# A change to a kernel

A Trainium2 kernel in raw Bass. Each change is traced through the code before it is run; then its result is given, and at the end why.

## The inputs

From the reference program:

~~~python
kernel_name = 'mk_gps_d2_gnn_r32_91c959'
~~~

The reference program's inputs, by name, type and shape:

~~~text
x: float32 [625, 256]
src: int32 [20625]
dst: int32 [20625]
edge_type_8: int32 [20625]
edge_weight1: float32 [20625, 1]
L0_gnn_basis: float32 [4, 256, 256]
L0_gnn_comp: float32 [8, 4]
L0_gnn_loop_weight: float32 [256, 256]
L0_gnn_bias_param: float32 [256]
L0_mix_Wq: float32 [256, 256]
L0_mix_bq: float32 [256]
L0_mix_Wk: float32 [256, 256]
L0_mix_bk: float32 [256]
L0_mix_Wv: float32 [256, 256]
L0_mix_bv: float32 [256]
L0_mix_Wo: float32 [256, 256]
L0_mix_bo: float32 [256]
L0_mix_W1: float32 [256, 1024]
L0_mix_b1: float32 [1024]
L0_mix_W2: float32 [1024, 256]
L0_mix_b2: float32 [256]
L0_mix_ln1_g: float32 [256]
L0_mix_ln1_b: float32 [256]
L0_mix_ln2_g: float32 [256]
L0_mix_ln2_b: float32 [256]
L0_ffn_Wr: float32 [256, 8]
L0_ffn_br: float32 [8]
L0_ffn_ln_g: float32 [8, 256]
L0_ffn_ln_b: float32 [8, 256]
L0_ffn_W1: float32 [8, 256, 1024]
L0_ffn_b1: float32 [8, 1024]
L0_ffn_W2: float32 [8, 1024, 256]
L0_ffn_b2: float32 [8, 256]
L1_gnn_W_bases: float32 [256, 128]
L1_gnn_W_comb: float32 [256, 96]
L1_gnn_b_comb: float32 [96]
L1_gnn_conv_bias: float32 [256]
L1_gnn_gn_weight: float32 [256]
L1_gnn_gn_bias: float32 [256]
L1_gnn_gn_mean_scale: float32 [256]
L1_mix_W_qk: float32 [2, 256, 256]
L1_mix_b_qk: float32 [2, 256]
L1_mix_W_v: float32 [256, 256]
L1_mix_b_v: float32 [256]
L1_mix_gamma: float32 [256]
L1_mix_beta: float32 [256]
L1_ffn_Wr: float32 [256, 64]
L1_ffn_br: float32 [64]
L1_ffn_W1: float32 [64, 256, 512]
L1_ffn_b1: float32 [64, 512]
L1_ffn_W2: float32 [64, 512, 256]
L1_ffn_b2: float32 [64, 256]
~~~

## The kernel

This version passes the check below. Parts that the changes do not touch are left out, as marked.

~~~python
from contextlib import ExitStack
import concourse.bass as bass
from concourse import mybir
F32 = mybir.dt.float32
BF16 = mybir.dt.bfloat16
I32 = mybir.dt.int32
U32 = mybir.dt.uint32
F16 = mybir.dt.float16
ALU = mybir.AluOpType
ACT = mybir.ActivationFunctionType
AX = mybir.AxisListType
N = 625
TP = 125
NT = N // TP
D = 256
KD = D // 128
NP = N + 1
HN = NP // 2
E = 20625
EP = 125
EC = E // EP
R0 = 8
NB0 = 4
DFF = 1024
E0, H0 = 8, 1024
E1, H1 = 64, 512
DB = 128
NH, NK, FH = 8, 12, 32
CAP = 64
NBLK = E0 + (2 * N - E0) // 128
NFULL = 14
SPARE = E1 * CAP
GC = 3
EG = EC // GC
WIN = 16
NW = -(-N // WIN)
NPAD = NW * WIN
KC = 3 * NB0 + 1
# ... lines 39 to 44 stand in the diff
NMB = -(-E // MB)
NDB = -(-NMB // 2)
# ... lines 47 to 55 left out
class Chain:
    def __init__(self, eng, sem):
        self.eng, self.sem, self.n, self.off = eng, sem, 0, None
    def mark(self, ins):
        self.n += 1
        ins.then_inc(self.sem, 1)
    def wait(self):
        self.eng.wait_ge(self.sem, self.n if self.off is None else self.off + self.n)
    def done(self, ins):
        self.mark(ins)
        self.wait()
    def enter(self, i, k):
        self.off, self.k, self.n0 = i * k, k, self.n
    def leave(self, count):
        assert self.n - self.n0 == self.k, (self.n - self.n0, self.k)
        self.n, self.off = self.n0 + self.k * count, None
def gps_kernel(nc, a):
    with ExitStack() as ctx:
        def sb(name, shape, dt=F32):
            return ctx.enter_context(nc.sbuf_tensor(name, shape, dt))
        def sem(name):
            return ctx.enter_context(nc.semaphore(name))
        ps = ctx.enter_context(nc.psum_tensor("ps", [128, 8, 512], F32))
        iota_f = sb("iota_f", [128, 128])
        iota16 = sb("iota16", [128, NPAD], F16)
        ident = sb("ident", [128, 128])
# ... lines 82 to 85 left out
        srcf = sb("srcf", [EP, EC])
        dstf = sb("dstf", [EP, EC])
        dstw = sb("dstw", [EP, EC])
        winlow = sb("winlow", [1, EG], I32)
        wide = sb("wide", [1, 1], I32)
        srcs = sb("srcs", [128, E // 128], I32)
        unsorted = sb("unsorted", [EP, 1])
# ... lines 93 to 112 left out
        basis = arena[:, 0:NB0 * KD * D].rearrange("p (b c d) -> p b c d", b=NB0, c=KD)
        adj5 = arena[0:TP, 6144:6144 + 5 * NT * NPAD].rearrange("p (k t n) -> p k t n", k=5, t=NT)
# ... lines 115 to 123 left out
        w1 = arena[:, 2048:2048 + KD * DFF].rearrange("p (c h) -> p c h", c=KD)
        w2 = arena[:, 2048 + KD * DFF:2048 + 2 * KD * DFF].rearrange("p (c d) -> p c d", c=DFF // 128)
# ... lines 126 to 129 left out
        x = sb("x", [TP, NT, D])
        xn = sb("xn", [TP, NT, D])
# ... lines 132 to 138 stand in the diff
        maskb = stage[:, :].bitcast(BF16)[:, 0:NT * N].rearrange("p (t n) -> p t n", t=NT)
        big = sb("big", [128, 8, NP])
        qphi = sb("qphi", [128, KD, NP])
        kphi_all = sb("kphi", [128, NT, D])
# ... lines 143 to 146 left out
        ksbd = sb("ksbd", [128, KD, 128])
        tmpf = sb("tmpf", [128, NP])
# ... lines 149 to 165 stand in the diff
        dinv = sb("dinv", [TP, NT])
        max5 = sb("max5", [128, 5])
        held = sb("held", [128, 1])
# ... lines 169 to 178 left out
        get = sb("get", [TP, 2, NT], U32)
# ... lines 180 to 182 left out
        flat = big[:, :, :].rearrange("p a b -> p (a b)")
# ... lines 184 to 186 left out
        aflag = held_rows[0:EP, 1500:1583].bitcast(BF16)[:, 0:EC]
        srcpm = held_rows[0:EP, 1584:1584 + EC].bitcast(I32)
        dpm = held_rows[0:EP, 1752:1752 + EC].bitcast(I32)
        dnx = held_rows[0:EP, 1920:1920 + EC].bitcast(I32)
        dcmp = held_rows[0:EP, 2088:2088 + EC]
        src16 = held_rows[0:EP, 2256:2339].bitcast(F16)[:, 0:EC]
        span = held_rows[:, 2340:2344].rearrange("p (h k) -> p h k", h=2)
        glow, ghigh, gover = (held_rows[0:1, 2344 + k * EG:2344 + (k + 1) * EG] for k in range(3))
        raw128 = held_rows[:, 2512:2768].bitcast(I32).rearrange("p (h e) -> p h e", h=2)
        row128 = held_rows[:, 2768:3024].rearrange("p (h e) -> p h e", h=2)
# ... lines 197 to 203 left out
        ohs = flat[0:EP, 1296:1296 + GC * NPAD].bitcast(BF16).rearrange("p (s u n) -> p s u n", s=2, u=GC)
        weighted = flat[0:EP, 3216:3216 + GC * KC * WIN].bitcast(BF16).rearrange("p (s u k n) -> p s u k n", s=2, u=GC,
                                                                                k=KC)
# ... lines 207 to 214 stand in the diff
        arep = late[:, 1024:1792].bitcast(BF16).rearrange("p (s n) -> p s n", s=3)
        runs = late[:, 1792:2816].rearrange("p (s n) -> p s n", s=2)
# ... lines 217 to 235 left out
        zerow = zerob[:, :].bitcast(F32).unsqueeze(1)
# ... lines 237 to 252 left out
        xs = nc.dram_tensor("xs", [SPARE + 2 * N, D], F32, kind="Internal")
        fys = nc.dram_tensor("fys", [NBLK * 128, D], F32, kind="Internal")
# ... lines 255 to 258 left out
        ld_basis = sem("ld_basis")
        ld_w, ld_lw = sem("ld_w"), sem("ld_lw")
        consts_ready = sem("consts_ready")
        dchain, achain, pchain = sem("dve_step"), sem("act_step"), sem("pool_step")
        ld_lists, ld_comp, ld_qkv, ld_wo = sem("ld_lists"), sem("ld_comp"), sem("ld_qkv"), sem("ld_wo")
        types_ready, types_mm, types_out = sem("types_ready"), sem("types_mm"), sem("types_out")
# ... lines 265 to 270 stand in the diff
        wide_out = sem("wide_out")
        acc_zero, flushed, slow_step = sem("acc_zero"), sem("flushed"), sem("slow_step")
        e_oh, e_used, sums_out = sem("e_oh"), sem("e_used"), sem("sums_out")
        p_mm, p_out = sem("p_mm"), sem("p_out")
        lists_ready, lists_stored, ends_got = sem("lists_ready"), sem("lists_stored"), sem("ends_got")
# ... lines 276 to 288 left out
        m_mm, m_out, m_pre, m_exp = sem("m_mm"), sem("m_out"), sem("m_pre"), sem("m_exp")
        m_relu = sem("m_relu")
# ... lines 291 to 305 left out
        xs_zero, put_ready, xs_put = sem("xs_zero"), sem("put_ready"), sem("xs_put")
# ... lines 307 to 320 left out
        def row(name, parts=TP):
            return rows[0:parts, ROWS.index(name), :]
# ... lines 323 to 327 left out
        n_w = 7
# ... lines 329 to 376 left out
        def _(sp):
# ... lines 378 to 417 left out
            sp.wait_ge(lists_ready, 2)
            sp.dma_start(src_list.ap().rearrange("(p c) -> p c", p=EP), src16[:, :]).then_inc(lists_stored, 16)
# ... lines 420 to 423 left out
            sp.dma_start(basis[:, :, :, :], a["L0_gnn_basis"].rearrange("b (c p) d -> p b c d", p=128)
                         ).then_inc(ld_basis, 16)
            sp.dma_start(wo[:, :, :], chunked(a["L0_mix_Wo"])).then_inc(ld_wo, 16)
# ... lines 427 to 433 stand in the diff
                             (wr1[:, :, :], chunked(a["L1_ffn_Wr"])),
                             (wbc[:, :, 0:DB], chunked(a["L1_gnn_W_bases"])),
                             (wbc[:, :, DB:], chunked(a["L1_gnn_W_comb"])),
                             (b2e1[:, :], a["L1_ffn_b2"])):
                sp.dma_start(dst, src).then_inc(ld_w, 16)
            sp.wait_ge(m_mm, 7)
# ... lines 440 to 522 left out
        def _(pool):
# ... lines 524 to 529 left out
            pool.tensor_copy(identb[:, :], ident[:, :]).then_inc(consts_ready, 1)
# ... lines 531 to 539 left out
            step.done(pool.memset(sameunit[:, :], 1.0))
            step.done(pool.affine_select(out=sameunit[:, :], in_=sameunit[:, :], compare_op=ALU.is_ge, fill=0.0,
# ... lines 542 to 548 stand in the diff
                    for t in range(NT):
                        pool.indirect_dma_start(xs.ap(), bass.IndirectOffsetOnAxis(ap=put[:, k, t:t + 1], axis=0),
                                                xn[:, t, :], None).then_inc(xs_put, 16)
# ... lines 552 to 557 left out
            pool.wait_ge(xs_zero, 16 * 5)
            dispatch(0)
            for q in range(2):
                pool.wait_ge(fy_stored[q], 16 * ((NFULL + 1 - q) // 2))
            def rest():
                for q in range(2):
                    pool.wait_ge(fy_stored[q], 16 * ((NBLK + 1 - q) // 2))
# ... lines 565 to 598 left out
        def _(pe):
# ... lines 600 to 610 left out
            def turned():
                pe.wait_ge(tr_copied, ntr[0])
# ... lines 613 to 631 left out
            pe.matmul(ps[0:EP, 3, 0:EG], ones[0:1, 0:EP], glow, start=True, stop=True).then_inc(ed_mm, 1)
            pe.wait_ge(comp_ready, 1)
            pe.wait_ge(types_out, 3)
            for q in range((NCU + 1) // 2):
                if q >= 3:
                    pe.wait_ge(coef_out, q - 2)
                for u in range(2 * q, min(2 * q + 2, NCU)):
# ... lines 639 to 649 stand in the diff
                nm[0] += 1
                m.then_inc(m_mm, 1)
            def feature_half(out, w, src, j, hf):
                for k in range(KD):
                    m = pe.matmul(out, w[:, k, j * 128:(j + 1) * 128], src[:, k, hf * HN:(hf + 1) * HN],
                                  start=(k == 0), stop=(k == KD - 1))
                return m
            def feature_major(w, src, j, b0):
# ... lines 658 to 665 stand in the diff
                    for k in range(KD):
                        m = pe.matmul(ps[0:TP, 6 + t // 2 % 2, (t % 2) * D:(t % 2 + 1) * D],
                                      xnT[:, k, t * TP:(t + 1) * TP], loopw[:, k, :], start=(k == 0),
                                      stop=(k == KD - 1))
                m.then_inc(adj_mm, 1)
            def turn_vectors():
                pe.wait_ge(ld_vec, 16 * n_vec)
                pe.wait_ge(sums_out, 2)
# ... lines 674 to 679 left out
            def queries(j):
                if j:
                    pe.wait_ge(m_out, 1)
                else:
                    turned()
                product(feature_major(wq, xnT, j, 6))
            def keys_values(t):
                pe.wait_ge(m_out, max(2, t + 1))
                for k in range(KD):
                    m = pe.matmul(ps[0:TP, 6 + t % 2, :], xnT[:, k, t * TP:(t + 1) * TP], wkv[:, k, :],
                                  start=(k == 0), stop=(k == KD - 1))
                product(m)
            def key_value_sums():
                pe.wait_ge(m_out, 7)
# ... lines 694 to 698 left out
            def attend(i):
                j, hf = i // 2, i % 2
                pe.wait_ge(m_out, 8 + i)
                pe.matmul(ps[:, 6, 0:HN], ksbd[:, j, :], qphi[:, j, hf * HN:(hf + 1) * HN], start=True, stop=True)
                product(pe.matmul(ps[:, 7, 0:HN], kvbd[:, j, :], qphi[:, j, hf * HN:(hf + 1) * HN],
                                  start=True, stop=True))
            def attended(t):
                pe.wait_ge(ld_wo, 16)
                pe.wait_ge(m_out, 12 if t < 2 else 12 + t - 1)
                for k in range(KD):
                    m = pe.matmul(ps[0:TP, 6 + t % 2, 0:D], xT2[:, k, t * TP:(t + 1) * TP], wo[:, k, :],
                                  start=(k == 0), stop=(k == KD - 1))
                product(m)
            def mixed_turn(j):
                pe.wait_ge(m_out, 17)
                pe.wait_ge(norm_ready, 2)
                turned()
                for t in range(NT):
                    m = pe.transpose(ps[:, 6 + t // 4, t % 4 * TP:(t % 4 + 1) * TP], ya[:, t, j * 128:(j + 1) * 128],
# ... lines 718 to 730 stand in the diff
            def window_sums(s, u, first):
                for t in range(NT):
                    at = s * 1536 + t * TCOL
                    m = pe.matmul(psflat[:, at:at + KC * WIN], ohs[:, s, u, t * TP:t * TP + 128],
                                  weighted[:, s, u].rearrange("p k n -> p (k n)"),
                                  start=first and t % 2 == 0, stop=False, skip_group_check=True)
                return m
            def narrow_groups():
# ... lines 739 to 750 stand in the diff
                    if w:
                        pe.wait_ge(flushed, w)
                    clear(range(3), 128)
                    with pe.Fori(0, EG) as i:
                        pe.wait_ge(e_oh, i + (w * EG + 1))
# ... lines 756 to 764 stand in the diff
                wide_groups()
                pe.nop()
            with pe.Else():
# ... lines 768 to 821 stand in the diff
                    for k in range(KD):
# ... lines 823 to 1158 left out
        def _(act):
            def sqrt_of(dst, src, count):
                act.wait_ge(var_ready, count)
                nc.scalar.activation(dst, src, ACT.Sqrt).then_inc(rstd_ready, 1)
            act.sem_inc(moe_act, 2)
# ... lines 1164 to 1170 left out
            for q in range((NCU + 1) // 2):
                act.wait_ge(coef_mm, q + 1)
# ... lines 1173 to 1209 stand in the diff
            def gates():
                moe["r"] += 1
# ... lines 1212 to 1227 left out
            def load_block(s, c):
                n_ = no(s, c, 0)
                act.dma_start(fx[:, c % 2, :], xs.ap()[bass.ds(n_ * 128, 128), :]).then_inc(fx_loaded[c % 2], 16)
# ... lines 1231 to 1324 left out
        def _(dve):
            v = nc.vector
            step = Chain(dve, dchain)
            done, mark = step.done, step.mark
            def mark_free(ins):
                ins.then_inc(mx_agg, 1)
# ... lines 1331 to 1336 stand in the diff
            ntr = [0]
            def turn(dst, b0=0):
# ... lines 1339 to 1351 left out
            def layernorm(dst, src, last=True):
                for t in range(NT):
                    mark(v.bn_stats(stats[:, t, :], src[:, t, :]))
                step.wait()
# ... lines 1356 to 1370 left out
            def all_tiles(name):
                return row(name).unsqueeze(1).to_broadcast([TP, NT, D])
            def affine(dst, g, b):
                done(tt(dst[:, :, :], dst[:, :, :], all_tiles(g), ALU.mult))
                return tt(dst[:, :, :], dst[:, :, :], all_tiles(b), ALU.add)
# ... lines 1376 to 1401 left out
            tt(compblk[:, :, :], compk[:, :].unsqueeze(1).to_broadcast([CU * R0, CU, KC]),
               sameunit[:, :].unsqueeze(2).to_broadcast([CU * R0, CU, KC]), ALU.mult).then_inc(comp_ready, 1)
            dve.wait_ge(ed_mm, 1)
            tt(types[:, :, :], ps[0:EP, 1, 0:EC].unsqueeze(2).to_broadcast([EP, EC, R0]),
               iota_f[0:EP, 0:R0].unsqueeze(1).to_broadcast([EP, EC, R0]), ALU.is_equal).then_inc(types_ready, 1)
# ... lines 1407 to 1410 left out
            done(v.tensor_reduce(ghigh, ps[0:1, 2, 256:256 + EC].rearrange("p (g u) -> p g u", u=GC), AX.X,
                                 ALU.max))
            dve.wait_ge(ed_low, 1)
# ... lines 1414 to 1440 stand in the diff
            def add_last(bank):
                return tt(x[:, 4, :], x[:, 4, :], ps[0:TP, bank, 0:D], ALU.add)
            def add_loop(part):
                dve.wait_ge(adj_mm, part + 1)
                (add_last(6) if part else add_four(6)).then_inc(sums_out, 1)
            def keep_vectors():
# ... lines 1447 to 1451 left out
                step.wait()
                dve.wait_ge(tr_copied, ntr[0])
                dve.wait_ge(sums_out, 2)
                done(tt(x[:, :, :], x[:, :, :], row("gbias").unsqueeze(1).to_broadcast([TP, NT, D]), ALU.add))
                mark(v.memset(vext[:, :, :, 128:129], 1.0))
            def queries(j):
                dve.wait_ge(m_mm, j + 1)
# ... lines 1459 to 1491 left out
            def attend(i):
                j, hf = i // 2, i % 2
                dve.wait_ge(m_mm, 9 + i)
                t3 = tmpf[:, hf * HN:(hf + 1) * HN]
                done(v.tensor_scalar(t3, ps[:, 6, 0:HN], 1e-6, None, ALU.add))
                done(v.reciprocal(t3, t3))
                tt(xT2[:, j, hf * HN:(hf + 1) * HN], ps[:, 7, 0:HN], t3, ALU.mult).then_inc(m_out, 1)
                dve.wait_ge(m_out, 9 + i)
            def attended(t):
                dve.wait_ge(m_mm, 13 + t)
                done(tt(ya[:, t, :], ps[0:TP, 6 + t % 2, 0:D], row("bo"), ALU.add))
                tt(ya[:, t, :], ya[:, t, :], xn[:, t, :], ALU.add).then_inc(m_out, 1)
            def first_norm():
                dve.wait_ge(m_out, 17)
                layernorm(ya, ya, last=False)
                affine(ya, "ln1_g", "ln1_b").then_inc(norm_ready, 1)
                nnorm[0] += 1
                dve.wait_ge(norm_ready, nnorm[0])
            def mixed_turn(j):
                ntr[0] += 1
# ... lines 1512 to 1526 stand in the diff
            def weigh_window(chain, s, cols):
                chain.done(tt(ohw[:, s], iota_f[0:EP, 0:WIN].unsqueeze(1).to_broadcast([EP, GC, WIN]),
                              cols.unsqueeze(2).to_broadcast([EP, GC, WIN]), ALU.is_equal))
            def spread_window(s, at):
                return tt(weighted[:, s], ohw[:, s].unsqueeze(2).to_broadcast([EP, GC, KC, WIN]),
                          coef[:, at, :].unsqueeze(3).to_broadcast([EP, GC, KC, WIN]), ALU.mult)
            def one_hot(s, u, col):
# ... lines 1534 to 1567 stand in the diff
                sums = psflat[0:TP, 0:NT * TCOL].rearrange("p (t n) -> p t n", t=NT)
                for w in range(NW):
                    wide_step.done(v.tensor_scalar(dstw[:, :], dstf[:, :], float(w * WIN), None, ALU.subtract))
                    with dve.Fori(0, EG) as i:
                        wide_step.enter(i, 1)
                        dve.wait_ge(e_used, i + (w * EG + 1))
                        at = bass.ds(i * GC, GC)
# ... lines 1575 to 1577 left out
                        spread_window(0, at).then_inc(e_oh, 1)
                        wide_step.leave(EG)
                    dve.wait_ge(e_used, (w + 1) * EG + 1)
                    win = slice(w * WIN, (w + 1) * WIN)
                    v.tensor_copy(adj5[:, 0:5, :, win], rows_of(sums, 0, 5)).then_inc(slow_flush, 1)
# ... lines 1583 to 1585 left out
                    dve.wait_ge(slow_flush, 3 * w + 2)
                    tt(adj5[:, 0:4, :, win], adj5[:, 0:4, :, win], rows_of(sums, 9, 13), ALU.add
# ... lines 1588 to 1620 stand in the diff
                dve.wait_ge(r_mm, r0 + 1)
                step.done(tt(lg[:, :, 0:ne], ps[0:TP, 6, 0:NT * ne].rearrange("p (t e) -> p t e", t=NT),
                             rb[0:TP, :].unsqueeze(1).to_broadcast([TP, NT, ne]), ALU.add))
                for k in range(2):
# ... lines 1625 to 1627 left out
                    step.wait()
                    for t in range(NT):
                        mark(v.max_index(i8[:, t, :], m8[:, t, :], cur[:, t, 0:ne]))
                    step.wait()
# ... lines 1632 to 1765 left out
            def one_hot(i):
                d = PE_DB[i]
                n = min(2 * MB, E - d * 2 * MB)
                dve.wait_ge(srep_loaded[i % 2], 16 * (i // 2 + 1))
                if i >= 2:
                    dve.wait_ge(msg_mm, min(2 * PE_DB[i - 2] + 2, NMB))
                for t in range(NT):
                    m = v.tensor_scalar(onehot[:, i % 2, t, 0:n], srep[:, i % 2, 0:n], nodeid[:, t:t + 1], None,
                                        ALU.is_equal)
                m.then_inc(onehot_ready, 1)
# ... lines 1776 to 1825 left out
            def queries():
                for j in range(KD):
                    dve.wait_ge(l_mm, j + 1)
                    c = VCOL["bqk"] + j
                    v.tensor_scalar(qphi[:, j, :].rearrange("p (b n) -> p b n", b=2), ps[:, 2 * j:2 * j + 2, 0:HN],
                                    vecs[:, c:c + 1], None, ALU.add).then_inc(l_out, 1)
# ... lines 1832 to 2052 left out
~~~

## The check

Each version is built for the chip and then run in the instruction-level simulator with its race detector on. The run must end, and the outputs must be finite and agree with the reference within bounds. A version can fail by a data race, a semaphore race, a deadlock, NaN or inf, wrong values, a read of memory that it has not written, or a refusal by the build. The simulator fills memory that was never written with NaN and refuses most reads of bytes that still belong to an earlier tile.

## Change 1, to the kernel above

~~~diff
--- before.py
+++ after.py
@@ -39,6 +39,8 @@
 CU = 15
 NCU = EC // CU
 TCOL = 256
+PARTS = ((0, 2), (2, 4), (4, 5))
+READY = (26, 48)
 ROWCH = (128, EC - 128)
 BIG = 2.0 ** 120
 MB = 512
@@ -132,7 +134,8 @@
         xnT = sb("xnT", [128, KD, NP])
         xT2 = sb("xT2", [128, KD, NP])
         ya = sb("ya", [TP, NT, D])
-        yb = sb("yb", [TP, NT, D])
+        yb_all = sb("yb", [128, NT, D])
+        yb = yb_all[0:TP]
         stats = sb("stats", [TP, NT, 6])
         mv = sb("mv", [TP, NT, 2])
         rstd = sb("rstd", [TP, NT])
@@ -149,17 +152,18 @@
         scr = sb("scr", [128, NP])
         tmpg = scr
         tmpr = scr[0:TP, 0:2 * D]
-        lg = sb("lg", [TP, NT, E1])
-        lg2 = sb("lg2", [TP, NT, E1])
-        m8 = sb("m8", [TP, NT, 8])
-        i8 = sb("i8", [TP, NT, 8], U32)
-        i8f = sb("i8f", [TP, NT, 8])
+        picks = sb("picks", [TP, 3 * NT * E1 + 3 * NT * 8])
+        lg, lg2, comb = (picks[:, k * NT * E1:(k + 1) * NT * E1].rearrange("p (t e) -> p t e", t=NT)
+                         for k in range(3))
+        m8, i8, i8f = (picks[:, 3 * NT * E1 + k * NT * 8:3 * NT * E1 + (k + 1) * NT * 8].rearrange(
+            "p (t e) -> p t e", t=NT) for k in range(3))
+        i8 = i8.bitcast(U32)
         gate = sb("gate", [TP, NT, 4])
-        comb = sb("comb", [TP, NT, E1])
-        combT = sb("combT", [128, N])
+        weights = sb("weights", [128, NT * NH * NK + N + 1])
+        combT = weights[:, NT * NH * NK:NT * NH * NK + N]
         bas = yb
         basT = combT
-        wgt = sb("wgt", [TP, NT, NH * NK])
+        wgt = weights[0:TP, 0:NT * NH * NK].rearrange("p (t k) -> p t k", t=NT)
         agg = big[0:TP, :, :].rearrange("p a b -> p (a b)")[:, 0:NT * 3 * DB].rearrange("p (t n) -> p t n", t=NT)
         aggmT = xT2[:, 0, 0:N]
         deg = sb("deg", [TP, NT])
@@ -207,8 +211,11 @@
         ohw = flat[0:EP, 3840:3840 + GC * WIN].bitcast(BF16).rearrange("p (s u n) -> p s u n", s=2, u=GC)
         coef = flat[0:EP, 3888:3888 + 1073].bitcast(BF16)[:, 0:EC * KC].rearrange("p (c k) -> p c k", k=KC)
         psflat = ps[:, :, :].rearrange("p b n -> p (b n)")
-        gT = [qphi[:, :, :], kphi_all[:, :, :].rearrange("p t d -> p (t d)")[:, 0:KD * NP].rearrange(
-            "p (c n) -> p c n", c=KD)]
+        sums_kept = [region[0:EP, 0:NT * KC * WIN].rearrange("p (t n) -> p t n", t=NT) for region in (picks, weights)]
+        gT = [region[:, 0:KD * 2 * TP].rearrange("p (c n) -> p c n", c=KD) for region in (tmpf, scr)]
+        hid = [region[:, j * NP:(j + 1) * NP] for region in (
+            qphi[:, :, :].rearrange("p c n -> p (c n)"), kphi_all[:, :, :].rearrange("p t d -> p (t d)"),
+            yb_all[:, :, :].rearrange("p t d -> p (t d)"), flat) for j in range(KD)]
         onehot = stage[:, :].bitcast(BF16).rearrange("p (s t n) -> p s t n", s=2, t=NT)
         late = shared[:, 8192:8192 + 4096]
         srep = late[0:TP, 0:1024].bitcast(F16).rearrange("p (s n) -> p s n", s=2)
@@ -265,6 +272,8 @@
         coef_mm, coef_out, comp_ready, unit_mask = (sem("coef_mm"), sem("coef_out"), sem("comp_ready"),
                                                     sem("unit_mask"))
         row_ready, row_mm = sem("row_ready"), sem("row_mm")
+        sums_mm, sums_out2, p_used, p_added, hid_free = (sem("sums_mm"), sem("sums_out2"), sem("p_used"),
+                                                         sem("p_added"), sem("hid_free"))
         flush_step, slow_flush = sem("flush_step"), sem("slow_flush")
         g_mm, g_out, g_used = sem("g_mm"), sem("g_out"), sem("g_used")
         edges_ready, ed_mm, ed_low, ed_out = sem("edges_ready"), sem("ed_mm"), sem("ed_low"), sem("ed_out")
@@ -427,7 +436,7 @@
             sp.wait_ge(lists_stored, 48)
             sp.wait_ge(row_mm, 1)
             sp.wait_ge(coef_out, 6)
-            sp.wait_ge(wide_out, 1)
+            sp.wait_ge(wide_out, 2)
             for dst, src in ((w1[:, :, :], chunked(a["L0_mix_W1"])),
                              (w2[:, :, :], chunked(a["L0_mix_W2"])),
                              (wr0[:, :, :], chunked(a["L0_ffn_Wr"])),
@@ -542,7 +551,32 @@
                                          base=0, pattern=[[-R0, CU]], channel_multiplier=1))
             pool.affine_select(out=sameunit[:, :], in_=sameunit[:, :], compare_op=ALU.is_ge, fill=0.0, base=R0 - 1,
                                pattern=[[R0, CU]], channel_multiplier=-1).then_inc(unit_mask, 1)
-            pool.memset(adj5[:, :, :, :], 0.0).then_inc(acc_zero, 1)
+            pool.memset(adj5[:, 3:5, :, :], 0.0).then_inc(acc_zero, 1)
+            def rows_of(g, k0, k1):
+                return sums_kept[g % 2][:, :, k0 * WIN:k1 * WIN].rearrange("p t (k n) -> p k t n", n=WIN)
+            def add_sums(g):
+                low = pool.value_load(winlow[0:1, g:g + 1], min_val=0, max_val=N - 1)
+                win = bass.ds(low, WIN)
+                pool.wait_ge(sums_out2, g + 1)
+                if g:
+                    pool.wait_ge(flushed, g)
+                pool.tensor_tensor(adj5[:, 0:5, :, win], adj5[:, 0:5, :, win], rows_of(g, 0, 5), ALU.add
+                                   ).then_inc(flush_step, 1)
+                pool.wait_ge(flush_step, 2 * g + 1)
+                pool.tensor_tensor(adj5[:, 0:4, :, win], adj5[:, 0:4, :, win], rows_of(g, 5, 9), ALU.add
+                                   ).then_inc(flush_step, 1)
+                pool.wait_ge(flush_step, 2 * g + 2)
+                pool.tensor_tensor(adj5[:, 0:4, :, win], adj5[:, 0:4, :, win], rows_of(g, 9, 13), ALU.add
+                                   ).then_inc(flushed, 1)
+            pool.wait_ge(ed_out, 2)
+            pool.wait_ge(acc_zero, 2)
+            spread = pool.value_load(wide[0:1, 0:1], min_val=0, max_val=E)
+            with pool.If(spread < 1):
+                for g in range(EG):
+                    add_sums(g)
+                pool.nop()
+            with pool.Else():
+                pool.nop()
             def dispatch(n):
                 pool.wait_ge(put_ready, n + 1)
                 for k in range(2):
@@ -639,11 +673,6 @@
                     m = pe.matmul(ps[0:EP, 5 + q % 3, (u % 2) * CU * KC:(u % 2 + 1) * CU * KC], typesT[:, u, :],
                                   compblk[:, :, :].rearrange("p c k -> p (c k)"), start=True, stop=True)
                 m.then_inc(coef_mm, 1)
-            pe.wait_ge(row_ready, 1)
-            pe.wait_ge(coef_out, 6)
-            for h, n in ((0, 128), (1, 32)):
-                m = pe.transpose(ps[:, 5, h * 128:h * 128 + n], row128[0:n, h, :], ident[0:n, 0:n])
-            m.then_inc(row_mm, 1)
             pe.wait_ge(ed_out, 2)
             nm = [0]
             def product(m):
@@ -658,8 +687,15 @@
                 for hf in range(2):
                     m = feature_half(ps[:, b0 + hf, 0:HN], w, src, j, hf)
                 return m
+            def list_rows():
+                pe.wait_ge(row_ready, 1)
+                pe.wait_ge(coef_out, 6)
+                for h, n in ((0, 128), (1, 32)):
+                    m = pe.transpose(ps[:, 6, h * 128:h * 128 + n], row128[0:n, h, :], ident[0:n, 0:n])
+                m.then_inc(row_mm, 1)
             def loop_product(part):
                 pe.wait_ge(ld_qkv, 64)
+                pe.wait_ge(wide_out, 2)
                 if part:
                     pe.wait_ge(sums_out, 1)
                 for t in (range(4), (4,))[part]:
@@ -718,13 +754,66 @@
                                      ident[0:TP, 0:TP])
                 m.then_inc(tr_mm, 1)
                 ntr[0] += 1
-            between = {1: [lambda: loop_product(0)], 2: [lambda: loop_product(1)], 4: [turn_vectors], 6: [lambda: queries(0)], 8: [lambda: queries(1)],
-                       11: [lambda: keys_values(0)], 13: [lambda: keys_values(1)], 15: [lambda: keys_values(2)],
-                       17: [lambda: keys_values(3)], 19: [lambda: keys_values(4)], 22: [key_value_sums],
-                       25: [lambda: attend(0)], 27: [lambda: attend(1)], 29: [lambda: attend(2)],
-                       31: [lambda: attend(3)], 34: [lambda: attended(0)], 35: [lambda: attended(1)],
-                       36: [lambda: attended(2)], 37: [lambda: attended(3)], 38: [lambda: attended(4)],
-                       48: [lambda: mixed_turn(0)], 50: [lambda: mixed_turn(1)]}
+            def hidden_half(i):
+                if i == 0:
+                    turned()
+                    pe.wait_ge(ld_w, 16 * n_w)
+                if i >= 2:
+                    pe.wait_ge(m_relu, i - 1)
+                product(feature_half(ps[:, 6 + i % 2, 0:HN], w1, xT2, i // 2, i % 2))
+            def mixed(t):
+                pe.wait_ge(m_relu, 16)
+                if t >= 2:
+                    pe.wait_ge(m_out, 17 + t - 1)
+                for k in range(8):
+                    m = pe.matmul(ps[0:TP, 6 + t % 2, 0:D], hid[k][:, t * TP:(t + 1) * TP], w2[:, k, :],
+                                  start=(k == 0), stop=(k == 7))
+                product(m)
+            def aggregate(part, b, c):
+                i = part * 8 + b * KD + c
+                t0, t1 = PARTS[part]
+                if i % 8 == 0:
+                    pe.wait_ge(flushed, READY[part] if part < 2 else EG)
+                    pe.wait_ge(ld_basis, 16)
+                    pe.wait_ge(m_out, 17 if part == 0 else 22)
+                    pe.wait_ge(hid_free, 1)
+                if i:
+                    pe.wait_ge(g_out, i)
+                for s in range(NT):
+                    m = pe.matmul(ps[:, 6, 0:(t1 - t0) * TP], xn[:, s, c * 128:(c + 1) * 128],
+                                  adj5[:, b, s, t0 * TP:t1 * TP], start=(s == 0), stop=(s == NT - 1))
+                m.then_inc(g_mm, 1)
+            def project(part, b):
+                t0, t1 = PARTS[part]
+                pe.wait_ge(g_out, part * 8 + KD * (b + 1))
+                if b == 0 and part:
+                    pe.wait_ge(p_added, part)
+                for t in range(t0, t1):
+                    for c in range(KD):
+                        m = pe.matmul(ps[0:TP, 7, (t - t0) * D:(t - t0 + 1) * D],
+                                      gT[b % 2][:, c, (t - t0) * TP:(t - t0 + 1) * TP], basis[:, b, c, :],
+                                      start=(b == 0 and c == 0 and t == t0), stop=False, skip_group_check=True)
+                m.then_inc(g_used, 1)
+            def part_steps(part):
+                steps = []
+                for b in range(NB0):
+                    for c in range(KD):
+                        steps.append(lambda b=b, c=c: aggregate(part, b, c))
+                        if b and c == 0:
+                            steps.append(lambda b=b: project(part, b - 1))
+                steps.append(lambda: project(part, NB0 - 1))
+                return steps
+            order = [(0, list_rows), (1, lambda: loop_product(0)), (2, lambda: loop_product(1)), (3, turn_vectors),
+                     (4, lambda: queries(0)), (6, lambda: queries(1))]
+            order += [(7 + t, lambda t=t: keys_values(t)) for t in range(NT)]
+            order += [(13, key_value_sums)]
+            order += [(15 + i, lambda i=i: attend(i)) for i in range(4)]
+            order += [(19 + t, lambda t=t: attended(t)) for t in range(NT)]
+            order += [(READY[0] + 1 + i // 2, f) for i, f in enumerate(part_steps(0))]
+            order += [(35, lambda: mixed_turn(0)), (36, lambda: mixed_turn(1))]
+            order += [(37 + i // 3, lambda i=i: hidden_half(i)) for i in range(16)]
+            order += [(43 + t, lambda t=t: mixed(t)) for t in range(NT)]
+            order += [(READY[1] + 1 + i // 2, f) for i, f in enumerate(part_steps(1))]
             def clear(banks, parts):
                 for b in banks:
                     pe.matmul(ps[0:parts, b, :], zerob[:, 0:parts], zerob[:, :], start=True, stop=True)
@@ -739,12 +828,13 @@
                 for g in range(EG):
                     pe.wait_ge(e_oh, g + 1)
                     if g >= 2:
-                        pe.wait_ge(flushed, g - 1)
+                        pe.wait_ge(sums_out2, g - 1)
                     for u in range(GC):
                         m = window_sums(g % 2, u, u == 0)
                     m.then_inc(e_used, 1)
-                    for piece in between.get(g, ()):
-                        piece()
+                    for at, piece in order:
+                        if at == g:
+                            piece()
             def wide_groups():
                 pe.sem_inc(e_used, 1)
                 for w in range(NW):
@@ -756,9 +846,9 @@
                         for u in range(GC):
                             m = window_sums(0, u, False)
                         m.then_inc(e_used, 1)
-                for g in sorted(between):
-                    for piece in between[g]:
-                        piece()
+                pe.sem_inc(flushed, EG - NW)
+                for at, piece in order:
+                    piece()
             spread = pe.value_load(wide[0:1, 0:1], min_val=0, max_val=E)
             counts = ntr[0], nm[0]
             with pe.If(spread > 0):
@@ -768,54 +858,8 @@
                 ntr[0], nm[0] = counts
                 narrow_groups()
                 pe.nop()
-            def hidden_half(i):
-                if i >= 3:
-                    pe.wait_ge(m_relu, i - 2)
-                product(feature_half(ps[:, 5 + i % 3, 0:HN], w1, xT2, i // 2, i % 2))
-            def mixed(t):
-                pe.wait_ge(m_relu, 16)
-                if t >= 3:
-                    pe.wait_ge(m_out, 17 + t - 2)
-                for k in range(8):
-                    m = pe.matmul(ps[0:TP, 5 + t % 3, 0:D], big[:, k, t * TP:(t + 1) * TP], w2[:, k, :],
-                                  start=(k == 0), stop=(k == 7))
-                product(m)
-            def aggregate(i):
-                b, c, hf = i // 4, i // 2 % 2, i % 2
-                if i >= 2:
-                    pe.wait_ge(g_out, i - 1)
-                for s in range(NT):
-                    m = pe.matmul(ps[:, 3 + i % 2, 0:HN], xn[:, s, c * 128:(c + 1) * 128],
-                                  adj5[:, b, s, hf * HN:(hf + 1) * HN], start=(s == 0), stop=(s == NT - 1))
-                m.then_inc(g_mm, 1)
-            def project(b):
-                pe.wait_ge(g_out, 4 * b + 4)
-                for t in range(NT):
-                    for c in range(KD):
-                        m = pe.matmul(ps[0:TP, t // 2, (t % 2) * D:(t % 2 + 1) * D], gT[b % 2][:, c, t * TP:(t + 1) * TP],
-                                      basis[:, b, c, :], start=(b == 0 and c == 0 and t % 2 == 0), stop=False,
-                                      skip_group_check=True)
-                m.then_inc(g_used, 1)
-            turned()
-            pe.wait_ge(ld_w, 16 * n_w)
-            pe.wait_ge(sums_out, 3)
-            pe.wait_ge(ld_basis, 16)
-            for i in range(16):
-                hidden_half(i)
-                if i % 4 == 3:
-                    aggregate(i // 4)
-            for i in range(4, 8):
-                aggregate(i)
-            for t in range(NT):
-                mixed(t)
-            project(0)
-            for i in range(8, 12):
-                aggregate(i)
-            project(1)
-            for i in range(12, 16):
-                aggregate(i)
-            project(2)
-            project(3)
+            for step in part_steps(2):
+                step()
             moe = dict(h=0, y=0, r=0)
             def router(ne, w_r, b2, logits_src):
                 for t in range(NT):
@@ -1173,37 +1217,63 @@
                 n = min(2, NCU - 2 * q) * CU
                 nc.scalar.copy(coef[:, 2 * q * CU:2 * q * CU + n, :].rearrange("p c k -> p (c k)"),
                                ps[0:EP, 5 + q % 3, 0:n * KC]).then_inc(coef_out, 1)
-            for j in range(KD):
+            def query_exp(j):
                 act.wait_ge(m_pre, j + 1)
                 nc.scalar.activation((tmpf, tmpg)[j][:, :], (tmpf, tmpg)[j][:, :], ACT.Exp).then_inc(m_exp, 1)
-            for q in range(4):
-                act.dma_start(xs.ap()[0:SPARE, :].rearrange("(q p r) d -> q p r d", q=4, p=128)[q],
-                              zerow.to_broadcast([128, SPARE // 512, D])).then_inc(xs_zero, 16)
-            act.dma_start(fys.ap()[NFULL * 128:NBLK * 128, :].rearrange("(p r) d -> p r d", p=128),
-                          zerow.to_broadcast([128, NBLK - NFULL, D])).then_inc(xs_zero, 16)
-            for t in range(NT):
+            def zero_rows():
+                for q in range(4):
+                    act.dma_start(xs.ap()[0:SPARE, :].rearrange("(q p r) d -> q p r d", q=4, p=128)[q],
+                                  zerow.to_broadcast([128, SPARE // 512, D])).then_inc(xs_zero, 16)
+                act.dma_start(fys.ap()[NFULL * 128:NBLK * 128, :].rearrange("(p r) d -> p r d", p=128),
+                              zerow.to_broadcast([128, NBLK - NFULL, D])).then_inc(xs_zero, 16)
+            def key_exp0(t):
                 act.wait_ge(m_pre, 3 + t)
                 nc.scalar.activation(tmpr[:, (t % 2) * D:(t % 2 + 1) * D], tmpr[:, (t % 2) * D:(t % 2 + 1) * D],
                                      ACT.Exp).then_inc(m_exp, 1)
-            sqrt_of(rstd[:, :], rstd[:, :], 2)
-            def keep_aggregate(i):
-                b, c, hf = i // 4, i // 2 % 2, i % 2
-                act.wait_ge(g_mm, i + 1)
-                if b >= 2 and i % 4 == 0:
-                    act.wait_ge(g_used, b - 1)
-                nc.scalar.copy(gT[b % 2][:, c, hf * HN:(hf + 1) * HN], ps[:, 3 + i % 2, 0:HN]).then_inc(g_out, 1)
-            for i in range(16):
+            def keep_hidden_half(i):
                 act.wait_ge(m_mm, 18 + i)
                 c = VCOL["b1"] + i // 2
-                nc.scalar.activation(big[:, i // 2, i % 2 * HN:(i % 2 + 1) * HN], ps[:, 5 + i % 3, 0:HN], ACT.Relu,
+                nc.scalar.activation(hid[i // 2][:, i % 2 * HN:(i % 2 + 1) * HN], ps[:, 6 + i % 2, 0:HN], ACT.Relu,
                                      bias=vecs[:, c:c + 1]).then_inc(m_relu, 1)
-                if i % 4 == 3:
-                    keep_aggregate(i // 4)
-            for i in range(4, 12):
-                keep_aggregate(i)
-            sqrt_of(rstd[:, :], rstd[:, :], 3)
-            for i in range(12, 16):
-                keep_aggregate(i)
+            def keep_aggregate(part, b, c):
+                act.wait_ge(g_mm, part * 8 + b * KD + c + 1)
+                if c == 0 and part * NB0 + b >= 2:
+                    act.wait_ge(g_used, part * NB0 + b - 1)
+                n = (PARTS[part][1] - PARTS[part][0]) * TP
+                nc.scalar.copy(gT[b % 2][:, c, 0:n], ps[:, 6, 0:n]).then_inc(g_out, 1)
+            def kept_part(part):
+                return [lambda b=b, c=c: keep_aggregate(part, b, c) for b in range(NB0) for c in range(KD)]
+            def keep_sums(g):
+                act.wait_ge(e_used, g + 1)
+                if g >= 2:
+                    act.wait_ge(flushed, g - 1)
+                at = g % 2 * 1536
+                nc.scalar.copy(sums_kept[g % 2],
+                               psflat[0:TP, at:at + NT * TCOL].rearrange("p (t n) -> p t n", t=NT)[:, :, 0:KC * WIN]
+                               ).then_inc(sums_out2, 1)
+            order = [(4, lambda: query_exp(0)), (6, lambda: query_exp(1))]
+            order += [(7 + t, lambda t=t: key_exp0(t)) for t in range(NT)]
+            order += [(13, zero_rows), (25, lambda: sqrt_of(rstd[:, :], rstd[:, :], 2))]
+            agg_at = [i for i in range(12) if i not in (3, 6, 9, 11)]
+            order += [(READY[0] + 1 + agg_at[i] // 2, f) for i, f in enumerate(kept_part(0))]
+            order += [(37 + i // 3, lambda i=i: keep_hidden_half(i)) for i in range(16)]
+            order += [(48, lambda: sqrt_of(rstd[:, :], rstd[:, :], 3))]
+            order += [(READY[1] + 1 + agg_at[i] // 2, f) for i, f in enumerate(kept_part(1))]
+            act.wait_ge(ed_out, 2)
+            spread = act.value_load(wide[0:1, 0:1], min_val=0, max_val=E)
+            with act.If(spread < 1):
+                for g in range(EG):
+                    keep_sums(g)
+                    for at, piece in order:
+                        if at == g:
+                            piece()
+                act.nop()
+            with act.Else():
+                for at, piece in order:
+                    piece()
+                act.nop()
+            for step in kept_part(2):
+                step()
             for n in (4, 5):
                 sqrt_of(rstd[:, :], rstd[:, :], n)
             moe = dict(r=0)
@@ -1331,6 +1401,7 @@
             def tt(out, p, q, op):
                 return v.tensor_tensor(out, p, q, op)
             v.memset(zerob[:, :], 0.0).then_inc(consts_ready, 1)
+            v.memset(adj5[:, 0:3, :, :], 0.0).then_inc(acc_zero, 1)
             for dst in (xnT, xT2, qphi):
                 mark(v.memset(dst[:, :, N:NP], 0.0))
             step.wait()
@@ -1414,27 +1485,33 @@
             done(tt(ghigh, ghigh, glow, ALU.subtract))
             mark(v.tensor_copy(winlow[:, :], glow))
             done(v.tensor_scalar(gover, ghigh, float(WIN), None, ALU.is_ge))
+            for part in range(2):
+                done(v.tensor_scalar(ghigh[:, READY[part]:EG], glow[:, READY[part]:EG], float(PARTS[part][1] * TP), None,
+                                     ALU.is_lt))
+                done(tt(gover[:, READY[part]:EG], gover[:, READY[part]:EG], ghigh[:, READY[part]:EG], ALU.max))
             v.tensor_reduce(wide[:, :], gover, AX.X, ALU.max).then_inc(ed_out, 1)
             dve.wait_ge(ed_mm, 2)
             tt(dstw[:, :].rearrange("p (g u) -> p g u", u=GC),
                dstf[:, :].rearrange("p (g u) -> p g u", u=GC),
                ps[0:EP, 3, 0:EG].unsqueeze(2).to_broadcast([EP, EG, GC]), ALU.subtract).then_inc(ed_out, 1)
             dve.wait_ge(ed_out, 2)
-            dve.wait_ge(ld_lists, 96)
-            mark(v.tensor_copy(src16[:, :], srcpm))
-            mark(v.tensor_copy(row128[:, 0, :], raw128[:, 0, :]))
-            v.tensor_copy(row128[0:32, 1, :], raw128[0:32, 1, :]).then_inc(row_ready, 1)
-            done(v.memset(dcmp[:, :], 0.0))
-            mark(tt(dcmp[0:EP, 0:EC - 1], dpm[:, 0:EC - 1], dnx[:, 0:EC - 1], ALU.not_equal))
-            done(tt(dcmp[0:EP - 1, EC - 1:EC], dpm[0:EP - 1, EC - 1:EC], dnx[0:EP - 1, EC - 1:EC], ALU.not_equal))
-            v.tensor_scalar(aflag[:, :], dcmp[:, :], -BIG, None, ALU.mult).then_inc(lists_ready, 2)
-            dve.wait_ge(lists_ready, 2)
-            done(v.memset(dcmp[:, :], 0.0))
-            mark(tt(dcmp[0:EP, 0:EC - 1], dpm[:, 0:EC - 1], dnx[:, 0:EC - 1], ALU.is_gt))
-            done(tt(dcmp[0:EP - 1, EC - 1:EC], dpm[0:EP - 1, EC - 1:EC], dnx[0:EP - 1, EC - 1:EC], ALU.is_gt))
-            v.tensor_reduce(unsorted[:, :], dcmp[:, :], AX.X, ALU.add).then_inc(wide_out, 1)
-            dve.wait_ge(row_mm, 1)
-            mark(v.tensor_copy(srcs[:, 0:160], ps[:, 5, 0:160]))
+            def edge_lists():
+                dve.wait_ge(ld_lists, 96)
+                mark(v.tensor_copy(src16[:, :], srcpm))
+                mark(v.tensor_copy(row128[:, 0, :], raw128[:, 0, :]))
+                v.tensor_copy(row128[0:32, 1, :], raw128[0:32, 1, :]).then_inc(row_ready, 1)
+                done(v.memset(dcmp[:, :], 0.0))
+                mark(tt(dcmp[0:EP, 0:EC - 1], dpm[:, 0:EC - 1], dnx[:, 0:EC - 1], ALU.not_equal))
+                done(tt(dcmp[0:EP - 1, EC - 1:EC], dpm[0:EP - 1, EC - 1:EC], dnx[0:EP - 1, EC - 1:EC], ALU.not_equal))
+                v.tensor_scalar(aflag[:, :], dcmp[:, :], -BIG, None, ALU.mult).then_inc(lists_ready, 2)
+                dve.wait_ge(lists_ready, 2)
+                done(v.memset(dcmp[:, :], 0.0))
+                mark(tt(dcmp[0:EP, 0:EC - 1], dpm[:, 0:EC - 1], dnx[:, 0:EC - 1], ALU.is_gt))
+                done(tt(dcmp[0:EP - 1, EC - 1:EC], dpm[0:EP - 1, EC - 1:EC], dnx[0:EP - 1, EC - 1:EC], ALU.is_gt))
+                v.tensor_reduce(unsorted[:, :], dcmp[:, :], AX.X, ALU.add).then_inc(wide_out, 1)
+            def keep_rows_list():
+                dve.wait_ge(row_mm, 1)
+                v.tensor_copy(srcs[:, 0:160], ps[:, 6, 0:160]).then_inc(wide_out, 1)
             def add_four(b0):
                 return tt(x[:, 0:4, :], x[:, 0:4, :], ps[0:TP, b0:b0 + 2, :].rearrange("p b (t d) -> p (b t) d", t=2),
                           ALU.add)
@@ -1512,15 +1589,35 @@
                 dve.wait_ge(tr_mm, ntr[0])
                 mark(v.tensor_copy(xT2[:, j, 0:4 * TP], ps[:, 6, 0:4 * TP]))
                 v.tensor_copy(xT2[:, j, 4 * TP:N], ps[:, 7, 0:TP]).then_inc(tr_copied, 1)
-            between = {2: [lambda: add_loop(0)], 3: [lambda: add_loop(1)], 5: [keep_vectors], 7: [lambda: queries(0)], 9: [lambda: queries(1)],
-                       12: [lambda: keys_values(0)], 14: [lambda: keys_values(1)], 16: [lambda: keys_values(2)],
-                       18: [lambda: keys_values(3)], 20: [lambda: keys_values(4)], 23: [key_value_sums],
-                       26: [lambda: attend(0)], 28: [lambda: attend(1)], 30: [lambda: attend(2)],
-                       32: [lambda: attend(3)], 35: [lambda: attended(0)], 36: [lambda: attended(1)],
-                       37: [lambda: attended(2)], 38: [lambda: attended(3)], 39: [lambda: attended(4)],
-                       43: [first_norm], 49: [lambda: mixed_turn(0)], 51: [lambda: mixed_turn(1)]}
-            dve.wait_ge(acc_zero, 1)
-            flushes = Chain(dve, flush_step)
+            def mixed(t):
+                dve.wait_ge(m_mm, 34 + t)
+                tt(ya[:, t, :], ya[:, t, :], ps[0:TP, 6 + t % 2, 0:D], ALU.add).then_inc(m_out, 1)
+            def add_bias():
+                v.memset(held[:, :], 0.0).then_inc(hid_free, 1)
+                done(tt(ya[:, :, :], ya[:, :, :], all_tiles("b2"), ALU.add))
+            def second_norm():
+                dve.wait_ge(m_out, 22)
+                layernorm(ya, ya, last=False)
+                done(affine(ya, "ln2_g", "ln2_b"))
+                done(tt(x[:, :, :], x[:, :, :], ya[:, :, :], ALU.add))
+            def add_part(part):
+                t0, t1 = PARTS[part]
+                dve.wait_ge(g_used, NB0 * (part + 1))
+                m = tt(x[:, t0:t1, :], x[:, t0:t1, :],
+                       ps[0:TP, 7, 0:(t1 - t0) * D].rearrange("p (t d) -> p t d", t=t1 - t0), ALU.add)
+                m.then_inc(p_added, 1)
+                dve.wait_ge(p_added, part + 1)
+            order = [(0, edge_lists), (1, keep_rows_list), (2, lambda: add_loop(0)), (3, lambda: add_loop(1)),
+                     (4, keep_vectors), (5, lambda: queries(0)), (6, lambda: queries(1))]
+            order += [(7 + t, lambda t=t: keys_values(t)) for t in range(NT)]
+            order += [(14, key_value_sums)]
+            order += [(15 + i, lambda i=i: attend(i)) for i in range(4)]
+            order += [(19 + t, lambda t=t: attended(t)) for t in range(NT)]
+            order += [(24, first_norm), (34, lambda: add_part(0)), (35, lambda: mixed_turn(0)),
+                      (36, lambda: mixed_turn(1)), (37, add_bias)]
+            order += [(43 + t, lambda t=t: mixed(t)) for t in range(NT)]
+            order += [(48, second_norm), (EG - 1, lambda: add_part(1))]
+            dve.wait_ge(acc_zero, 2)
             wide_step = Chain(dve, slow_step)
             def rows_of(sums, k0, k1):
                 return sums[:, :, k0 * WIN:k1 * WIN].rearrange("p t (k n) -> p k t n", n=WIN)
@@ -1534,34 +1631,19 @@
                 return v.tensor_scalar(ohs[:, s, u, :], iota16[0:EP, :], col, None, ALU.is_equal)
             def narrow_groups():
                 for g in range(EG + 2):
-                    f, s = g - 2, g % 2
-                    sums = psflat[0:TP, s * 1536:s * 1536 + NT * TCOL].rearrange("p (t n) -> p t n", t=NT)
-                    if f >= 0:
-                        low = dve.value_load(winlow[0:1, f:f + 1], min_val=0, max_val=N - 1)
-                        win = bass.ds(low, WIN)
-                        dve.wait_ge(e_used, f + 1)
-                        if f:
-                            dve.wait_ge(flushed, f)
-                        flushes.mark(tt(adj5[:, 0:5, :, win], adj5[:, 0:5, :, win], rows_of(sums, 0, 5), ALU.add))
+                    if g >= 2:
+                        dve.wait_ge(e_used, g - 1)
                     if g < EG:
+                        s = g % 2
+                        weigh_window(wide_step, s, dstw[:, g * GC:(g + 1) * GC])
+                        for u in range(GC):
+                            one_hot(s, u, srcf[:, g * GC + u:g * GC + u + 1])
                         dve.wait_ge(coef_out, min(g * GC // (2 * CU) + 1, 6))
-                        weigh_window(flushes, s, dstw[:, g * GC:(g + 1) * GC])
-                        one_hot(s, 0, srcf[:, g * GC:g * GC + 1])
-                    if f >= 0:
-                        flushes.wait()
-                        flushes.mark(tt(adj5[:, 0:4, :, win], adj5[:, 0:4, :, win], rows_of(sums, 5, 9), ALU.add))
-                    if g < EG:
-                        one_hot(s, 1, srcf[:, g * GC + 1:g * GC + 2])
-                        one_hot(s, 2, srcf[:, g * GC + 2:g * GC + 3])
-                    if f >= 0:
-                        flushes.wait()
-                        tt(adj5[:, 0:4, :, win], adj5[:, 0:4, :, win], rows_of(sums, 9, 13), ALU.add
-                           ).then_inc(flushed, 1)
-                    if g < EG:
                         spread_window(s, slice(g * GC, (g + 1) * GC)).then_inc(e_oh, 1)
-                    if f >= 0:
-                        for piece in between.get(f, ()):
-                            piece()
+                    if g >= 2:
+                        for at, piece in order:
+                            if at == g - 2:
+                                piece()
                 dve.wait_ge(flushed, EG)
             def wide_groups():
                 dve.wait_ge(coef_out, 6)
@@ -1588,33 +1670,23 @@
                        ).then_inc(slow_flush, 1)
                     dve.wait_ge(slow_flush, 3 * w + 3)
                     v.memset(held[:, :], 0.0).then_inc(flushed, 1)
-                for g in sorted(between):
-                    for piece in between[g]:
-                        piece()
+                for at, piece in order:
+                    piece()
             spread = dve.value_load(wide[0:1, 0:1], min_val=0, max_val=E)
             counts = step.n, nsq[0], nnorm[0], ntr[0]
-            with dve.If(spread > 0):
-                wide_groups()
+            with dve.If(spread < 1):
+                narrow_groups()
                 dve.nop()
             with dve.Else():
                 step.n, nsq[0], nnorm[0], ntr[0] = counts
-                narrow_groups()
+                wide_step.n = 0
+                wide_groups()
                 dve.nop()
             v.memset(held[:, :], 0.0).then_inc(sums_out, 1)
             for s in range(NT):
                 tt(adjT[:, s, s * TP:(s + 1) * TP], adjT[:, s, s * TP:(s + 1) * TP], ident[0:TP, 0:TP],
                    ALU.add).then_inc(adj_ready, 1)
-            for t in range(NT):
-                dve.wait_ge(m_mm, 34 + t)
-                done(tt(yb[:, t, :], ps[0:TP, 5 + t % 3, 0:D], row("b2"), ALU.add))
-                tt(yb[:, t, :], yb[:, t, :], ya[:, t, :], ALU.add).then_inc(m_out, 1)
-            dve.wait_ge(m_out, 22)
-            layernorm(yb, yb, last=False)
-            done(affine(yb, "ln2_g", "ln2_b"))
-            done(tt(x[:, :, :], x[:, :, :], yb[:, :, :], ALU.add))
-            dve.wait_ge(g_used, 4)
-            mark(add_four(0))
-            done(add_last(2))
+            add_part(2)
             moe = dict(y=0, r=0, x=0, g=0)
             def router(ne, rb, kept):
                 r0 = moe["r"]
~~~

### Trace

1. Hunks in order.
 - Constants: PARTS, READY = (26, 48).
 - SBUF: yb becomes 128 partitions. lg, lg2, comb, m8, i8 and i8f are packed into `picks`; combT and wgt into `weights`.
 - Views: sums_kept lies over picks/weights, gT over tmpf/scr, and hid over qphi, kphi_all, yb_all and flat.
 - Semaphores: sums_mm, sums_out2, p_used, p_added, hid_free.
 - SP: waits `wide_out` 2 instead of 1.
 - Pool: clears adj5 planes 3–4, then adds the window sums.
 - PE: list_rows moves to bank 6; hidden_half, mixed, aggregate and project are called from an `order` list inside the group loop; the tail keeps part 2 only.
 - ACT: copies the sums (keep_sums) and runs its own `order`.
 - DVE: clears adj5 planes 0–2, adds READY tests to gover, makes edge_lists a piece, stops flushing, and has a new `order` with add_part, add_bias and second_norm; the If arms swap.

2. Sizes. EC = 20625/125 = 165 and EG = 165/3 = 55. NW = 40, NPAD = 640, KC = 13. sums_kept needs 5·13·16 = 1040 columns; `picks` has 960 + 120 = 1080 and `weights` has 480 + 626 = 1106. gT needs 2·250 = 500 of 626. hid needs 2·626 = 1252, against 1280 in kphi_all and yb_all; in flat it ends at 1252, below ohs at 1296. These views fit. What else lies in flat 0:1252 is left out.

3. Can a Pool add touch columns that PE already reads? Part 0 reads columns 0:250 after `flushed` 26. The new DVE loop raises gover wherever glow[26:] < 250, and likewise glow[48:] < 500, so the narrow arm runs only when later windows start beyond those columns. `low` is at most 624, and 624 + 16 = 640. Pool's operands are all SBUF, which its lack of PSUM access permits; PSUM is drained by ACT into sums_kept. Its chained adds wait on flush_step 2g+1 and 2g+2, so each add sees the earlier one complete.

4. The bank handover. Group g writes banks 0–2 or 3–5 after `pe.wait_ge(sums_out2, g - 1)`. ACT's keep_sums(g) waits e_used g+1, and from g = 2 also flushed g-1 before reusing sums_kept. Could group 1 meet a coefficient copy in bank 5? list_rows runs at g = 0 and waits coef_out 6, so every copy is done before group 1. Bank 6 passes from list_rows to keep_rows_list, and loop_product waits wide_out 2, whose second increment comes from that very copy.

5. DVE's inner loop at trip g: wait e_used g-1, weigh_window, three one_hots, spread_window with e_oh, then the pieces whose key is g-2. At g = 2 it needs e_used 1 (group 0 issued), runs edge_lists, and releases list_rows, where PE stands in piece 0. At g = 3 it needs e_used 2; PE issues group 1 and then waits in loop_product(0) for wide_out 2, which keep_rows_list gives. Pieces 2 and 3 run the same way: PE's loop_product(1) at 2 waits sums_out 1 from DVE's piece 2. The first trips make progress.

6. Middle trips. PE's keys 4 and 6 for queries follow DVE keys 4 and 5 (tr_copied, m_out 1). keys_values runs at 7–11 on both; key_value_sums is at 13 on PE and 14 on DVE; attend is at 15–18; attended at 19–23, giving m_out 17. first_norm on DVE at 24 (trip 26) needs ACT's square root, placed at 25. ACT first does keep_sums(25), which needs e_used 26; group 25 needs e_oh 26, issued on DVE's trip 25, before trip 26's pieces. This closes.

7. Now PE's key 27, the first of part 0: `(READY[0] + 1 + i // 2, f)` with i = 0 is aggregate(0, 0, 0). There i = 0, so `if i % 8 == 0:` holds and PE waits flushed 26, ld_basis 16, m_out 17 and `pe.wait_ge(hid_free, 1)`. flushed 26 is reachable: beyond Pool's own earlier increments, Pool's add of group 25 needs only sums_out2 26. Who raises hid_free?

8. hid_free is created in this diff, so no unchanged omitted line can increment it. Its one increment is in add_bias: `v.memset(held[:, :], 0.0).then_inc(hid_free, 1)`. DVE's list places it at `(37, add_bias)`, so it runs on trip g = 39, after `dve.wait_ge(e_used, 38)`.

9. Values when PE reaches that wait: groups 0–27 have been issued, so e_used can reach 28 and no more. DVE goes on: trip 29 needs e_used 28 and passes; its pieces have key 27, and there are none. Trip 30 waits e_used 29, which only group 28's matmuls raise. Group 28 stands behind the hid_free wait in PE's program order. So DVE waits for PE's e_used 29, and PE waits for DVE's hid_free 1.

10. Could something else break the loop? ACT stops too: at g = 27 it runs keep_aggregate(0, 0, 0), waiting g_mm 1, which PE has not produced. Pool stops when no further sums_out2 arrives. None of them raises e_used or hid_free. Even without the e_used wait, DVE key 34 is add_part(0), waiting g_used 4 from the part 0 projections, ahead of add_bias at 37; this is a second cycle.

11. The wide arm: PE runs its pieces in list order, and aggregate(0, 0, 0) comes right after attended. DVE's list has first_norm, then add_part(0) waiting g_used 4, then add_bias. PE again waits hid_free while DVE waits g_used. Both arms block, so the value of `spread` does not matter.

12. Remaining places, briefly. acc_zero 2 needs both memsets, one from Pool and one from DVE, so either order meets it. In the wide arm PE's `pe.sem_inc(flushed, EG - NW)` adds 15 to DVE's 40, making 55. The early DVE memset of adj5 planes 0–2 could meet another arena view among the omitted lines; those lines do not show it, so nothing is concluded. `i8.bitcast(U32)` keeps a 4-byte width. No build refusal is visible.

13. Weighing: a race could only come from unseen arena or flat neighbours, while the cycle at group 27 holds on every schedule and in both arms. The forecast is a hang, with PE in aggregate(0, 0, 0) on hid_free and DVE on e_used 29.

Verdict before the run: it deadlocks (chance of passing: 3 in 100).

### Result

The version deadlocked.

~~~text
DeadlockException: Deadlock detected!
simulate(): machine quiescent with 54 timeline(s) still parked — deadlock:
  core 0 I-10673: parked on SemWait { wait: SyncWait { sync_type: semaphore, id: 142, ant_name: Some("e_used"), wait_mode: sem_ge_imm, wait_value: Some(29), wait_reg: None }, receive_overhead_ns: 7 }
  core 0 I-134: parked on SemWait { wait: SyncWait { sync_type: semaphore, id: 201, ant_name: Some("blk_ready"), wait_mode: sem_ge_imm, wait_value: Some(1), wait_reg: None }, receive_overhead_ns: 0 }
  core 0 I-1350: parked on SemWait { wait: SyncWait { sync_type: semaphore, id: 124, ant_name: Some("sums_out2"), wait_mode: sem_ge_imm, wait_value: Some(29), wait_reg: None }, receive_overhead_ns: 8 }
[cut]
~~~

## Trying a fix

Steps 7 to 9 found it: DVE's `e_used` 29 needs group 28, behind PE's premature `hid_free` wait; Pool's `sums_out2` 29 follows. Gate `hidden_half(0)` instead. `mixed_turn(0)` also lacks `p_added` 1: it may overwrite bank 7 before `add_part(0)` reads.

~~~diff
--- before.py
+++ after.py
@@ -748,4 +748,5 @@
             def mixed_turn(j):
                 pe.wait_ge(m_out, 17)
+                pe.wait_ge(p_added, 1)
                 pe.wait_ge(norm_ready, 2)
                 turned()
@@ -757,4 +758,5 @@
             def hidden_half(i):
                 if i == 0:
+                    pe.wait_ge(hid_free, 1)
                     turned()
                     pe.wait_ge(ld_w, 16 * n_w)
@@ -777,5 +779,4 @@
                     pe.wait_ge(ld_basis, 16)
                     pe.wait_ge(m_out, 17 if part == 0 else 22)
-                    pe.wait_ge(hid_free, 1)
                 if i:
                     pe.wait_ge(g_out, i)
~~~

Part 0 can now finish by PE key 32. DVE trip 36 then raises `p_added` for PE key 35, and trip 39, needing `e_used` 38, raises `hid_free` after group 37. Both arms order these pieces acyclically. The remaining risk is a conflict in omitted code over `scr`, `flat` or the arena that the hang concealed; the printed banks and counts agree, so a pass is likelier than not. Chance of passing: 72 in 100.

The patched version passed the check.

The run confirms that the group loop now ends in the simulator; it was not run on a chip. The patch cures the hang but keeps more order than the printed lines need: `turned()` in `hidden_half(0)` already follows mixed_turn(1)'s copies, so the wait for trip 39 is not needed there. By the printed lines, deleting the `hid_free` wait would do. "Both arms" rests on code: the wide arm was not run.

## Why change 1 failed

By the code, a wait placed ahead of work that its own increment depends on can never end. Before the change, aggregates followed the group loop, and projections used banks 0 to 2, apart from mixed_turn's. Sharing bank 7 needs add_part(0)'s read ordered before mixed_turn(0)'s overwrite. The cycle would hang a chip too: the Trainium skill, "Debugging Trainium Hangs", counts unsatisfiable semaphore waits as a cause.

The trace in hindsight. The forecast was right, by the real cause; steps 7 to 9 decided it. Step 13's remark that a race could only come from unseen arena or flat neighbours is wrong: the printed lines also leave bank 7 open between add_part(0)'s read and mixed_turn(0)'s transpose of tile 4. The hang stopped the run before that point, and the trace missed it. The patched version adds the wait on p_added.

Step 10's second cycle and step 11's wide arm also rest on the early hid_free wait; the patched version has neither cycle. Step 13 places the cycle at group 27 in both arms; in the wide arm it would come after all the groups, as step 11 has it. The wide arm was not run, as Pool's park on sums_out2 lies in the narrow arm.

Step 6 rests partly on left-out lines (queries, keys_values and key_value_sums on DVE). Step 12's doubt on the early adj5 memset and its reading of `i8.bitcast(U32)` are settled, in the simulator and the build, by the patched version, which leaves both lines unchanged.

To carry over. When pieces of work are slotted into a group loop by key on several engines, find for each new wait the key of each increment that it counts and check that the incrementing engine can reach that trip on the groups and pieces issued before the wait. When such a wait is moved or deleted, check also which reuse of a buffer or PSUM bank it kept from being reached.
